# A change to a kernel

A Trainium2 kernel in raw Bass. Each change is traced through the code before it is run; then its result is given, and at the end why.

## The inputs

From the reference program:

~~~python
kernel_name = 'mk_xattn_seq_d4_seqx_r8_4ece1c'
~~~

The reference program's inputs, by name, type and shape:

~~~text
x: float32 [4, 256, 160]
ctx_768: float32 [4, 512, 96]
L0_xattn_Wq: float32 [160, 160]
L0_xattn_Wk: float32 [96, 160]
L0_xattn_Wv: float32 [96, 160]
L0_xattn_Wo: float32 [160, 160]
L0_xattn_bo: float32 [160]
L1_xattn_n1_g: float32 [160]
L1_xattn_n1_b: float32 [160]
L1_xattn_q1: float32 [160, 160]
L1_xattn_k1: float32 [160, 160]
L1_xattn_v1: float32 [160, 160]
L1_xattn_o1_w: float32 [160, 160]
L1_xattn_o1_b: float32 [160]
L1_xattn_n2_g: float32 [160]
L1_xattn_n2_b: float32 [160]
L1_xattn_q2: float32 [160, 160]
L1_xattn_k2: float32 [96, 160]
L1_xattn_v2: float32 [96, 160]
L1_xattn_o2_w: float32 [160, 160]
L1_xattn_o2_b: float32 [160]
L1_xattn_n3_g: float32 [160]
L1_xattn_n3_b: float32 [160]
L1_xattn_ff_w1: float32 [160, 1280]
L1_xattn_ff_b1: float32 [1280]
L1_xattn_ff_w2: float32 [640, 160]
L1_xattn_ff_b2: float32 [160]
L2_xattn_Wq: float32 [160, 160]
L2_xattn_Wk: float32 [96, 160]
L2_xattn_Wv: float32 [96, 160]
L2_xattn_Wq_ca: float32 [4, 160]
L2_xattn_Wk_ca: float32 [96, 160]
L2_xattn_Wv_ca: float32 [96, 160]
L2_xattn_Wout: float32 [160, 160]
L2_xattn_b_out: float32 [160]
L3_xattn_n1_g: float32 [160]
L3_xattn_n1_b: float32 [160]
L3_xattn_q1: float32 [160, 160]
L3_xattn_k1: float32 [160, 160]
L3_xattn_v1: float32 [160, 160]
L3_xattn_o1_w: float32 [160, 160]
L3_xattn_o1_b: float32 [160]
L3_xattn_n2_g: float32 [160]
L3_xattn_n2_b: float32 [160]
L3_xattn_q2: float32 [160, 160]
L3_xattn_k2: float32 [96, 160]
L3_xattn_v2: float32 [96, 160]
L3_xattn_o2_w: float32 [160, 160]
L3_xattn_o2_b: float32 [160]
L3_xattn_n3_g: float32 [160]
L3_xattn_n3_b: float32 [160]
L3_xattn_ff_w1: float32 [160, 1280]
L3_xattn_ff_b1: float32 [1280]
L3_xattn_ff_w2: float32 [640, 160]
L3_xattn_ff_b2: float32 [160]
~~~

## The kernel

This version passes the check below. Parts that the changes do not touch are left out, as marked.

~~~python
from contextlib import ExitStack
import numpy as np
import concourse.bass as bass
from concourse import mybir
F32 = mybir.dt.float32
FR = mybir.dt.float32r
ALU = mybir.AluOpType
ACT = mybir.ActivationFunctionType
AX = mybir.AxisListType
B, SQ, D = 4, 256, 160
SK, C = 512, 96
P = 128
TQ = SQ // P
DH = D // 2
FF = 4 * D
FC = FF // P
NCA = 4
NENC = SK - NCA
EPS = 1e-5
ATT = {
    0: dict(kind="cross", H=20, dh=8, sr=32, nq=SQ, nk=SK, hps=2, hpm=1),
    1: dict(kind="self", H=20, dh=8, sr=32, nq=SQ, nk=SQ, hps=2, hpm=2),
    2: dict(kind="cross", H=20, dh=8, sr=32, nq=SQ, nk=SK, hps=2, hpm=1),
    3: dict(kind="enc", H=8, dh=20, sr=64, nq=SQ, nk=NENC, hps=2, hpm=1),
    4: dict(kind="ca", H=8, dh=20, sr=64, nq=C, nk=SQ, hps=2, hpm=2),
    5: dict(kind="self", H=20, dh=8, sr=32, nq=SQ, nk=SQ, hps=2, hpm=2),
    6: dict(kind="cross", H=20, dh=8, sr=32, nq=SQ, nk=SK, hps=2, hpm=1),
}
PHASES = [(0,), (1,), (2,), (4, 3), (5,), (6,)]
WARM_UP = 4
LAST_WARM = 4
LAST_FEED = ("ff3", B - 1)
N_CONST = 8
N_BANK = 7
N_P = 8
RING = 4
RUN = 1
PV_LAG = 2
FIRST_W = 3
K_LEAD = 4
TAIL = 40
BG_LEAD = 11
M_LEAD = 8
W_MAIN = {"q0": (0, 160), "o0": (160, 320), "q3": (320, 480), "o3": (480, 640)}
W_BLOCK = {"qkv": (0, 480), "o1": (480, 640), "q2": (640, 800), "o2": (800, 960)}
W_CTX = {0: (0, 320), 3: (320, 640), "ca": (640, 960)}
BIAS = {0: 0, 1: 1, 2: 2, "ff1": 3, 3: 4, 5: 5, 6: 6, "ff3": 7}
LNS = {1: 0, 2: 1, "ff1": 2, 5: 3, 6: 4, "ff3": 5}
PHASE = {u: ph for ph, us in enumerate(PHASES) for u in us}
def instance(u, b):
    return B * PHASE[u] + b
def chunk_rows(nk, c):
    return min(P, nk - P * c)
def of(u):
    return P // ATT[u]["sr"]
def half(u, h):
    return h % of(u) // (of(u) // 2)
def same_half(u, qd):
    hs = range(4 * qd, 4 * qd + 4)
    return [[h for h in hs if half(u, h) == k] for k in range(2)]
def runs(u):
    n_c = -(-ATT[u]["nk"] // P)
    return [list(range(c, min(c + RUN, n_c))) for c in range(0, n_c, RUN)]
def items_of(u, qd):
    a, tiles = ATT[u], q_tiles(u)
    per = [[(t, rows, hs[i:i + a["hpm"]]) for i in range(0, 2, a["hpm"]) for t, rows in tiles] for hs in same_half(u, qd)]
    return [item for both in zip(per[1], per[0]) for item in both]
def q_tiles(u):
    return [(t, P) for t in range(TQ)] if ATT[u]["nq"] == SQ else [(TQ, ATT[u]["nq"])]
def merge(one, other):
    out, j = [], 0
    for i, s in enumerate(one):
        out.append(s)
        while j < (i + 1) * len(other) // len(one):
            out.append(other[j])
            j += 1
    return out + other[j:]
def ctx_keys(u, b):
    s = []
    for pair in range(2):
        s += [("kv_proj", u, b, t) for t in (2 * pair, 2 * pair + 1)]
        s += [("k_tr", u, b, pair, gg) for gg in range(3 if ATT[u]["sr"] == 32 else 2)]
    return s
def queries(u, b):
    return [("q_proj", u, b)] + [("q_tr", u, b, gg) for gg in range(3 if ATT[u]["sr"] == 32 else 2)]
def normed(tag, b):
    return [("ln", tag, b), ("norm", tag, b), ("h_tr", tag, b)]
def before(ph, b):
    if ph == 0:
        return [[("ctx_tr", b)] + ctx_keys(0, b), [("h_tr", 0, b)] + queries(0, b)]
    if ph in (1, 4):
        u = PHASES[ph][0]
        return [normed(u, b) + [("qkv_proj", u, b, t) for t in range(TQ)] + [("k_tr", u, b, 0, gg) for gg in range(3)]
                + [("q_tr", u, b, gg) for gg in range(3)]]
    if ph == 3:
        return [[("ca_q", b), ("q_tr", 4, b, 0)] + ctx_keys(3, b) + [("ca_kv", b), ("x_keys", b), ("k_tr", 4, b, 0, 0), ("k_tr", 4, b, 0, 1)],
                [("h_tr", 3, b)] + queries(3, b)]
    u = PHASES[ph][0]
    return [normed(u, b) + queries(u, b), ctx_keys(u, b)]
def behind(ph, b):
    def output(u):
        return [("x_bias", u, b)] + [("o_nat", u, b, i) for i in range(3)] + [("o_tr", u, b), ("o_proj", u, b)]
    def feed(tag):
        first = [("ln", tag, b), ("x_bias", tag, b), ("norm", tag, b), ("f_tr", tag, b)]
        if (tag, b) == LAST_FEED:
            return first + [(kind, tag, b, i) for i in range(3) for kind in ("ff_g", "ff_a")] + [("ff_o", tag, b)]
        return (first + [("ff_g", tag, b, i) for i in range(3)] + [("gelu", tag, b)]
                + [("ff_a", tag, b, i) for i in range(3)] + [("ff_o", tag, b)])
    if ph == 3:
        return [("x_bias", 3, b), ("o_nat", 3, b, 0), ("o_tr", 3, b), ("c_o", b), ("o_proj", 3, b)]
    steps = output(PHASES[ph][0])
    return steps + feed("ff1") if ph == 2 else steps + feed("ff3") + [("store", b)] if ph == 5 else steps
def last_rows(b):
    return [("o_nat", 4, b, 0), ("c_tr", b), ("c_q", b), ("c_s", b), ("c_norm", b), ("c_p", b)]
def rounded_weights(k):
    return [(kind, k, part) for part in range(2) for kind in ("w_in", "w_high", "w_low")]
def plan():
    quads, slots, span = [], [], []
    for ph, us in enumerate(PHASES):
        for b in range(B):
            first = len(slots)
            for u in us:
                a = ATT[u]
                n_c = -(-a["nk"] // P)
                for qd in range(a["H"] // 4):
                    n, start = len(quads), len(slots)
                    for c in range(n_c):
                        for k, heads in enumerate(same_half(u, qd)):
                            slots.append(dict(n=n, u=u, b=b, c=c, heads=heads, last=c == n_c - 1 and k == 1))
                    quads.append(dict(n=n, b=b, u=u, qd=qd, start=start, n_c=n_c, first=start == first, slots=list(range(start, len(slots))),
                                      items=items_of(u, qd)))
            span.append((first, len(slots)))
    due = {}
    def put(s, rank, step):
        due[step] = (s, rank, len(due))
    for q in quads:
        n, s0 = q["n"], q["start"]
        w = FIRST_W if q["first"] else len(quads[n - 1]["slots"])
        hi = s0 - M_LEAD
        lo = hi - w
        m = len(q["items"])
        if ATT[q["u"]]["sr"] == 32:
            put(lo - K_LEAD, 0, ("kdma", n))
        for i in range(m):
            put(lo + (i * w) // m, 1, ("max", n, i))
        put(hi, 2, ("negm", n))
        put(hi, 3, ("mtr", n))
        for i, cs in enumerate(runs(q["u"])):
            last = max(s for s in q["slots"] if slots[s]["c"] == cs[-1])
            put(last + PV_LAG, 2, ("pv", n, i))
        put(q["slots"][-1] + PV_LAG, 3, ("oev", n))
    total = len(slots)
    lead = M_LEAD + FIRST_W + K_LEAD + 1
    stages = [[], [], [], []]
    def spread(lo, hi, steps):
        for i, step in enumerate(steps):
            put(lo + i * max(hi - lo, 1) / len(steps), 4, step)
    stages[2].append(([("ctx_tr", b) for b in range(B)], [rounded_weights(0)]))
    spread(span[0][1], span[3][1], rounded_weights(0))
    for k in range(len(PHASES) * B):
        ph, b = divmod(k, B)
        lists = before(ph, b)
        spread(span[k - 1][0] - lead if k else -80, span[k][0] - lead, spread_lists(lists))
        first = [("k_tr", 0, 0, 1, 2), ("q_tr", 0, 0, 2)] if k == 1 else []
        stages[k % 2].append((first, lists))
        last = {u: [q["n"] for q in quads if q["b"] == b and q["u"] == u][-1] for u in PHASES[ph]}
        until = span[k + 1][1] if k + 1 < len(span) else total + TAIL
        if ph == 3:
            spread(quads[last[4]]["slots"][-1] + PV_LAG + 1, span[k][1], last_rows(b))
            stages[2].append(([("oev", last[4])], [last_rows(b)]))
        spread(span[k][1] + PV_LAG + 1 - BG_LEAD, until, behind(ph, b))
        stages[3 if k == len(PHASES) * B - 1 else 2].append(([("oev", last[PHASES[ph][-1]])], [behind(ph, b)]))
        if (ph, b) == (3, B - 1):
            stages[2].append(([], [rounded_weights(1)]))
            spread(span[k][1], span[k + 2][1], rounded_weights(1))
    for s in range(total):
        put(s, -1, ("st", s))
    order, place = simulate(quads, slots, due, stages)
    return order, place, quads, slots
def takes_buffer(step):
    kind = step[0]
    if kind in ("kv_proj", "qkv_proj", "k_tr", "x_keys"):
        u, b = (4, step[1]) if kind == "x_keys" else step[1:3]
        last = kind == "k_tr" and step[4] == (1 if ATT[u]["sr"] == 64 else 2)
        return "ks", (u, b, step[3] // 2 if kind == "kv_proj" else step[3] if kind == "k_tr" else 0), last
    if kind in ("w_in", "w_high", "w_low"):
        return "gate", step[1:], kind == "w_low"
    if kind in ("ff_g", "gelu", "ff_a", "ff_o"):
        return None if step[1:3] == LAST_FEED else ("gate", step[2], kind == "ff_o")
    if kind == "ca_q" or kind == "q_tr" and step[1] == 4:
        return "qs_ca", step[1] if kind == "ca_q" else step[2], kind == "q_tr"
    if kind in ("q_proj", "q_tr") and step[1] == 3:
        return "qs_enc", step[2], kind == "q_tr" and step[3] == 1
    if kind in ("c_tr", "c_q", "c_s", "c_norm", "c_p", "c_o") or kind == "o_nat" and step[1] == 4:
        return "c", step[2 if kind == "o_nat" else 1], kind == "c_o"
    return None
def ring_places(quads):
    own = [q["n"] for q in quads if ATT[q["u"]]["sr"] == 32]
    return {n: (i % RING, i // RING, own[i - RING] if i >= RING else None) for i, n in enumerate(own)}
def spread_lists(lists):
    return merge(*lists) if len(lists) == 2 else lists[0]
def cost(step, quads):
    kind = step[0]
    act = lambda *ns: [("act", sum(60 + 0.834 * n for n in ns))]
    dve = lambda *ns: [("dve", sum(60 + 1.05 * n for n in ns))]
    f32 = lambda n: 1.67 * n
    if kind in ("kdma", "max", "negm", "mtr", "pv", "oev", "st"):
        q = [q for q in quads if step[1] in q["slots"]][0] if kind == "st" else quads[step[1]]
        u = q["u"]
        a = ATT[u]
        nq, nk, groups = a["nq"], a["nk"], 4 * a["sr"] // P
    elif kind in ("kv_proj", "k_tr", "q_tr", "q_proj", "qkv_proj", "o_nat") and len(step) > 2:
        a = ATT[step[1]]
        n_g = a["H"] * a["sr"] // P
    if kind == "kdma":
        return 0, [("dma", 2600)]
    if kind == "low":
        return 0, dve(*{"kv_proj": [160], "qkv_proj": [160, 160], "q_proj": [320], "ca_q": [160], "f_tr": [256, 256]}[step[1][0]])
    if kind == "max":
        rows = a["hpm"] * nk
# ... lines 221 to 227 left out
    if kind == "pv":
        return len(runs(u)[step[2]]) * nq * 1.57, []
    if kind == "oev":
        return 0, act(nq)
    if kind in ("k_tr", "q_tr"):
        if step[1] == 4 and kind == "q_tr":
            return 4 * TR, act(4 * C)
        n = min(2, n_g - 2 * step[-1])
        return 2 * n * TR, act(n * SQ)
    if kind == "o_nat":
        n = len(parts_of(step[1], step[3]))
        return n * TR, dve(4 * n, 32 * n, LINK)
    if kind in ("ff_g", "ff_a"):
        n = min(2, FC - 2 * step[3])
        return n * 4 * 107, (act if kind == "ff_g" else dve)(*n * [SQ])
    return {
        "ctx_tr": (4 * TR, act(32, 512)), "kv_proj": (f32(320), act(320, 160)),
        "q_proj": (f32(640), act(640)), "qkv_proj": (f32(960), act(320, 320, 160)),
        "h_tr": (4 * TR, act(256, 256)), "f_tr": (4 * TR, act(512)), "o_tr": (4 * TR, act(256, 256)),
        "o_proj": (f32(640), dve(320)), "ln": (0, [("dve", 760), ("pool", 910)]), "norm": (0, dve(200, 200) if step[1] not in ("ff1", "ff3") else dve(160, 160, 160, 160, 128)),
        "w_in": (0, [("dma", 3000)]), "w_high": (0, act(FC * SQ)), "w_low": (0, dve(FC * SQ)),
        "x_bias": (0, [("pool", 821)]), "x_keys": (0, act(640, 320) + dve(320)),
        "gelu": (0, [("act", 3700)]), "ff_o": (f32(10 * D), dve(320)), "ca_q": (f32(160), act(320)),
        "ca_kv": (350, dve(32, 32, 160)), "c_tr": (2 * TR, act(96, 96)), "c_q": (f32(4 * 96), act(96, 96)),
        "c_s": (f32(64), dve(32, 32) + act(32)), "c_norm": (0, dve(32, 8, 32)), "c_p": (f32(256), act(256)), "c_o": (f32(512), dve(256, 256)),
        "store": (0, []),
    }[kind]
LINK = 60
TR = 109
HANDOFF = 210
MODE = 95
ENTER = {"rows": 195, "full": 195, "columns": 92}
STALL = 60
DMA_LATENCY = 2000
HORIZON = 12000
PATIENCE = 800
OTHERS = 0.1
def read_out(q):
    if q["qd"] or q["b"] < 2 and PHASE[q["u"]] == 0:
        return []
    ph, b = divmod(instance(q["u"], q["b"]) - 2, B)
    if q["u"] == 4:
        return [("o_nat", 4, b, 0)] if ph == 3 else []
    u = PHASES[ph][-1]
    return [("o_nat", u, b, 0 if u == 3 else 2)]
def simulate(quads, slots, due, stages):
    streams = [[("st", s) for s in range(len(slots))], [], [], []]
    places = ring_places(quads)
    for q in quads:
        n = q["n"]
        streams[1] += [("kdma", n)] * (n in places) + [("max", n, i) for i in range(len(q["items"]))] + [("negm", n)]
        streams[2].append(("mtr", n))
        streams[3] += [("pv", n, i) for i in range(len(runs(q["u"])))] + [("oev", n)]
    last_of, last_quad = {}, {}
    for q in quads:
        last_quad[instance(q["u"], q["b"])] = q
    for step in due:
        if step[0] in ("k_tr", "q_tr"):
            last_of[step[:3]] = step
    pv_of = {}
    for q in quads:
        for i, cs in enumerate(runs(q["u"])):
            for s in q["slots"]:
                if slots[s]["c"] in cs:
                    pv_of[s] = ("pv", q["n"], i)
    def free(step, k):
        if k < 0:
            return []
        q = last_quad[k]
        if step[0] == "k_tr" and ATT[q["u"]]["sr"] == 32:
            return [("max", q["n"], len(q["items"]) - 1)]
        return [("oev", q["n"])]
    def needs(step):
        if step[0] == "q_tr" and step[1] == 4:
            return data_needs(step) + ([("oev", max(q["n"] for q in quads if q["u"] == 4 and q["b"] == step[2] - 2))] if step[2] >= 2 else [])
        return data_needs(step) + (free(step, instance(4 if step[0] == "x_keys" else step[1], step[1 if step[0] == "x_keys" else 2])
                                        - (2 if step[0] == "k_tr" else 3))
                                   if step[0] in ("kv_proj", "qkv_proj", "x_keys", "k_tr", "q_tr") else [])
    def data_needs(step):
        kind = step[0]
        if kind == "kdma":
            q = quads[step[1]]
            before = places[q["n"]][2]
            return [last_of["k_tr", q["u"], q["b"]]] + ([("st", quads[before]["slots"][-1])] if before is not None else [])
        if kind == "max":
            q = quads[step[1]]
            return [last_of["q_tr", q["u"], q["b"]], ("kdma", q["n"]) if q["n"] in places else last_of["k_tr", q["u"], q["b"]]]
        if kind == "negm":
            return [("max", step[1], len(quads[step[1]]["items"]) - 1)] + ([("mtr", step[1] - 1)] if step[1] else [])
# ... lines 317 to 321 left out
        if kind == "pv":
            cs = runs(quads[step[1]]["u"])[step[2]]
            return ([("st", max(s for s in quads[step[1]]["slots"] if slots[s]["c"] == cs[-1]))]
                    + ([("oev", step[1] - 1)] if step[1] and step[2] == 0 else []))
        if kind == "oev":
            return [("pv", step[1], len(runs(quads[step[1]]["u"])) - 1)] + read_out(quads[step[1]])
        if kind == "kv_proj":
            return [("ctx_tr", step[2])]
        if kind == "k_tr":
            u, b, pr = step[1:4]
            return [("x_keys", b)] if u == 4 else [("low", ("qkv_proj", u, b, 1))] if ATT[u]["kind"] == "self" else [("low", ("kv_proj", u, b, 2 * pr + 1))]
        if kind == "q_tr":
            u, b = step[1:3]
            return [("low", ("ca_q", b) if u == 4 else ("qkv_proj", u, b, 1) if ATT[u]["kind"] == "self" else ("q_proj", u, b))]
        if kind in ("q_proj", "qkv_proj"):
            return [("h_tr", step[1], step[2])]
        if kind == "o_tr":
            return [("o_nat", step[1], step[2], i) for i in range(1 if step[1] == 3 else 3)]
        if kind == "o_proj":
            return [("c_o", step[2]) if step[1] == 3 else ("o_tr", *step[1:]), ("x_bias", *step[1:])]
        if kind == "h_tr":
            tag, b = step[1:]
            return [("norm", tag, b)] if tag in LNS else [("ff_o", "ff1", b)] if tag == 3 else []
        if kind in ("ln", "x_bias"):
            return [(*ROWS_FROM[step[1]], step[2])] if step[1] else []
        if kind == "norm":
            return [("ln", *step[1:])]
        if kind == "low":
            return [step[1]]
        if kind == "f_tr":
            return [("norm", *step[1:])] + ([("ff_o", "ff3", B - 2)] if step[1:] == LAST_FEED else [])
        if kind in ("ff_g", "ff_a"):
            return [("low", ("f_tr", *step[1:3])), ("w_low", 0 if step[1] == "ff1" else 1, 1)]
        if kind == "gelu":
            return [("ff_g", *step[1:], i) for i in range(3)]
        if kind == "ff_o":
            return [("ff_a", *step[1:], i) for i in range(3)]
        if kind == "x_keys":
            return [("ff_o", "ff1", step[1])]
        if kind == "ca_kv":
            return [("ctx_tr", step[1])] + ([("c_o", step[1] - 2)] if step[1] >= 2 else [])
        chain = {"c_tr": ("o_nat", 4, step[1], 0), "c_q": ("c_tr", step[1]), "c_s": ("c_q", step[1]),
                 "c_norm": ("c_s", step[1]),
                 "c_p": ("c_norm", step[1]), "c_o": ("c_p", step[1]), "store": ("ff_o", "ff3", step[1])}
        return [chain[kind]] if kind in chain else []
    info = {}
    def facts(step):
        if step not in info:
            pe, after = cost(step, quads)
            side = None
            if step[0] == "st":
                side = half(slots[step[1]]["u"], slots[step[1]]["heads"][0])
            if step[0] == "max":
                side = half(quads[step[1]]["u"], quads[step[1]]["items"][step[2]][2][0])
            shape = "rows" if step[0] in ("st", "max") else "columns" if step[0] == "pv" else "full"
            info[step] = (needs(step), pe, after, shape, side, takes_buffer(step), due.get(step, (-10**6, 0, 0)), banks_of(step))
        return info[step]
    class State:
        def __init__(self, other=None):
            self.past = other.past if other else {}
            self.done = dict(other.done) if other else {}
            self.heads = list(other.heads) if other else [0] * len(streams)
            self.stage = list(other.stage) if other else [0] * len(stages)
            self.chains = [[list(c) for c in a] for a in other.chains] if other else [[] for _ in stages]
            self.low = list(other.low) if other else []
            self.held = dict(other.held) if other else {}
            self.clock = dict(other.clock) if other else dict(pe=0, act=0, dve=0, pool=0, dma=0)
# ... lines 389 to 392 left out
        def at(self, step):
            return self.done[step] if step in self.done else self.past.get(step)
        def firsts(self):
            for p, queue in enumerate(stages):
                if (all(c[1] == len(c[0]) for c in self.chains[p]) and self.stage[p] < len(queue)
                        and all(self.at(x) is not None for x in queue[self.stage[p]][0])):
# ... lines 399 to 403 left out
            for p, chains in enumerate(self.chains):
                for j, (c, at) in enumerate(chains):
                    if at < len(c):
                        yield c[at], ("chain", p, j)
            for step in self.low:
                yield step, ("low", step)
        def choices(self):
            out = []
            for step, home in list(self.firsts()):
                need, pe, _, shape, side, lock, rank, banks = facts(step)
                times = [self.at(x) for x in need]
                if None in times or lock and self.held.get(lock[0]) not in (None, lock[1]):
                    continue
                start = max(times, default=0)
# ... lines 418 to 426 left out
                        continue
                    ready = [x for x in open_at if x[0] <= max(start, seen)]
                    t, bank = max(ready) if ready else min(open_at)
                    start = max(start, t)
                key = (max(start, seen), rank) if pe else (max(start, self.clock["pe"]), (-10**6, 0, 0))
                out.append((key, start, free, home, step, bank))
            return out
        def take(self, choice):
            _, start, free, home, step, bank = choice
            _, pe, after, shape, side, lock, _, _ = facts(step)
            if home[0] == "stream":
                self.heads[home[1]] += 1
            elif home[0] == "chain":
                self.chains[home[1]][home[2]][1] += 1
            else:
                self.low.remove(step)
            if lock:
                self.held[lock[0]] = None if lock[2] else lock[1]
            t = start
            if pe:
                begin = max(start + (STALL if start > free - 100 and shape != "columns" else 0), free)
                self.mode, t = shape, begin + pe
                if shape == "rows":
                    self.lanes[side], self.clock["pe"] = t, begin + (pe / 2 if step[0] == "st" else 0)
                else:
                    self.lanes, self.clock["pe"] = [t, t], t
                self.work += pe / 2 if shape == "rows" else pe
            for eng, ns in after:
                t = self.clock[eng] = max(t + HANDOFF, self.clock[eng]) + ns
                self.work += OTHERS * ns
            self.done[step] = t + (DMA_LATENCY if step[0] in ("kdma", "w_in") else HANDOFF)
            if step[0] in LOW:
                self.low.append(("low", step))
            if bank is not None:
                self.banks[bank] = ("low", step) if step[0] in LOW else step
        def worth(self, choice):
            ahead = State(self)
            begin = max(self.lanes)
            ahead.take(choice)
            while max(ahead.lanes) < begin + HORIZON:
                left = ahead.choices()
                if not left:
                    break
                ahead.take(min(left, key=lambda c: c[0]))
            return (ahead.work - self.work) / (max(ahead.lanes) - begin)
    state, order, place = State(), [], {}
    while True:
        left = state.choices()
        if not left:
            return order, place
        best = min(left, key=lambda c: c[0])
        if facts(best[4])[1]:
            first = {}
            for c in sorted(left, key=lambda c: c[0]):
                if facts(c[4])[1] and c[0][0] <= best[0][0] + PATIENCE:
                    first.setdefault(facts(c[4])[3], c)
            if len(first) > 1:
                best = max(first.values(), key=state.worth)
        state.take(best)
        state.past.update(state.done)
        state.done = {}
        order.append(best[4])
        if best[5] is not None:
            place[best[4]] = best[5]
SPARE = {"ctx_tr", "kv_proj", "k_tr", "q_proj", "q_tr", "qkv_proj", "o_nat", "o_tr", "o_proj", "h_tr", "ff_g", "ff_a",
         "ff_o", "f_tr", "ca_q", "ca_kv", "c_tr", "c_q", "c_s", "c_p", "c_o", "mtr"}
BANKED = SPARE | {"st", "max"}
def banks_of(step):
    return range(N_BANK) if step[0] in BANKED else ()
LOW = {"kv_proj", "qkv_proj", "q_proj", "ca_q", "f_tr"}
SIGNALS = {
    "negm_ready": {"negm"},
    "out_full": {"pv_last"}, "out_taken": {"oev"}, "k_high": {"kv_proj", "x_keys", "qkv_proj"}, "x_split": {"x_keys"},
    "q_high": {"q_proj", "ca_q"}, "f_high": {"f_tr"}, "up_high": {"w_high"}, "up_ready": {"w_low"}, "x_biased": {"x_bias"}, "var_ready": {"ln"},
    "rstd_ready": {"ln"}, "xn_ready": {"norm"}, "gate_ready": {"gelu"}, "c_exp": {"c_s"}, "c_probs": {"c_norm"},
}
ROWS_FROM = {1: ("o_proj", 0), 2: ("o_proj", 1), "ff1": ("o_proj", 2), 3: ("ff_o", "ff1"), 5: ("o_proj", 3),
             6: ("o_proj", 5), "ff3": ("o_proj", 6)}
def parts_of(u, i):
    if u == 4:
        return [(qd, 0, C) for qd in range(2)]
    if u == 3:
        return [(qd, t, P) for t in range(TQ) for qd in range(2)]
    return [(qd, i, P) for qd in range(4)] if i < 2 else [(4, t, P) for t in range(TQ)]
def build(nc, io):
    order, place, quads, slots = plan()
    value, seen, turn, uses = {}, {}, {}, N_BANK * [0]
    for step in order:
# ... lines 515 to 517 left out
        for name, by in SIGNALS.items():
            if kinds & by:
                seen[name] = seen.get(name, 0) + 1
                value[name, step] = seen[name]
        if step[0] in BANKED:
            turn[step] = (place[step], uses[place[step]])
            uses[place[step]] += 1
    with ExitStack() as ctx:
        def sb(name, shape, dt=F32):
            return ctx.enter_context(nc.sbuf_tensor(name, shape, dt))
        def sem(name):
            return ctx.enter_context(nc.semaphore(name))
        pv_ps = ctx.enter_context(nc.psum_tensor("pv_ps", [P, 512], F32))
        bank_ps = [ctx.enter_context(nc.psum_tensor(f"bank_ps{i}", [P, 512], F32)) for i in range(N_BANK)]
# ... lines 532 to 543 left out
        identr = sb("identr", [P, P], FR)
        spread = sb("spread", [C, SQ])
        kmask = sb("kmask", [DH, 2, 32])
        vmask = sb("vmask", [32, D])
        halfpow = sb("halfpow", [P, TQ])
        def two(name, shape, dt=F32):
            return B // 2 * [sb(f"{name}{i}", shape, dt) for i in range(2)]
        def three(name, shape, dt=F32):
            return [sb(f"{name}{i}", shape, dt) for i in range(3)]
# ... lines 553 to 597 left out
        S = {name: sem(name) for name in SIGNALS}
# ... lines 599 to 603 left out
        s_ident, s_wc = sem("ident_in"), sem("context_weights_in")
        s_ca = [sem(f"last_rows_in{b}") for b in range(B)]
        s_blk = [sem(f"block_weights{i}") for i in range(2)]
        s_used = sem("probs_used")
# ... lines 608 to 619 left out
        def side(u, h):
            k = half(u, h)
            return slice(64 * k, 64 * k + 64)
        def key_op(n, h):
            u, b = quads[n]["u"], quads[n]["b"]
            g = h // of(u)
            if n in places:
                return ring[side(u, h), places[n][0], h % 2, :]
            if u == 4:
                return (kca[b][:, g, :] if g < 2 else kdense[b][:, 4, (g - 2) * SQ:(g - 1) * SQ])[side(u, h), :]
            return kdense[b][side(u, h), g, :]
        def query_rows(u, b, h):
            return query_op(u, b)[side(u, h), h // of(u), :]
        used_after, count = {}, 0
        for step in order:
            if step[0] == "pv":
                for s in quads[step[1]]["slots"]:
                    if slots[s]["c"] in runs(quads[step[1]]["u"])[step[2]]:
                        if slots[s]["last"]:
                            used_after[s] = (S["out_full"], step[1] + 1)
                        else:
                            count += 1
                            used_after[s] = (s_used, count)
        def query_op(u, b):
            return qTc[b] if ATT[u]["kind"] == "ca" else qT[instance(u, b) % 3]
        def new_sums(step):
            if step[0] not in ("kv_proj", "qkv_proj") or step[3]:
                return None
            k = instance(step[1], step[2])
            if k < 3 or ATT[step[1]]["dh"] == ATT[PHASES[(k - 3) // B][0]]["dh"]:
                return None
            return k
        sums_set = {}
        for step in order:
            if new_sums(step) is not None:
                sums_set[new_sums(step)] = len(sums_set) + 1
        def values(u, b):
            return (v20 if ATT[u]["dh"] == 8 else v8)[instance(u, b) % 3]
        def ends(tag, b):
            return b == B - 1 and tag in (6, "ff3")
        def hidden(tag, b):
            return hT_in[b]
        def natural(tag, b):
            return out_natural(tag, b) if tag in ("ff1", "ff3") else nat_in[b][:, :, :]
        def out_hidden(tag, b):
            return hT_in[B - 1] if ends(tag, b) else hT_out
        def out_natural(tag, b):
            return nat_end if ends(tag, b) else nat_out[:, :, :]
        def biased(tag, b):
            return nat_in[B - 2] if ends(tag, b) else xb
        def gate_of(tag, b):
            return gate_end if ends(tag, b) else gate
        def moments(tag, b):
            i = 2 if tag in ("ff1", "ff3") and not ends(tag, b) else b % 2
            return stats[i], mv[i], rstd[i]
        def taken(eng, step):
            b, k = turn[step]
            eng.wait_ge(bank_taken[b], k + 1)
        def query_stack(u, b):
            return qs20[b] if ATT[u]["sr"] == 32 else qs8
        def block_in(eng, u, b):
            eng.wait_ge(s_blk[0 if u in (1, 2) else 1], 64)
        def wts(name, lo=0, hi=None):
            a, b = W_BLOCK[name]
            return slice(a + lo, a + hi if hi is not None else b)
        def context_in(sp, b):
            sp.dma_start(ctx_n[b], io["ctx"][b].rearrange("(t r) c -> r t c", r=P)).then_inc(s_in[b], 16)
        def rows_in(sp, b):
            sp.dma_start(x[b][:, :, :], io["x"][b].rearrange("(t r) d -> r t d", r=P)).then_inc(s_x[b], 16)
        with nc.Block() as block:
            @block.sync
            def _(sp):
                def block_weights(k):
                    sp.dma_start(wb[:, :, :], io["w_blk"][k % 2]).then_inc(s_blk[k], 16)
                    for dst, src in ((wd, "w_down"), (wbc, "w_blkc")):
                        sp.dma_start(dst[:, :], io[src][k % 2]).then_inc(s_blk[k], 16)
                    sp.dma_start(ff_ln[:, :, :], io["ff_ln"][k:k + 1].broadcast_to([P, 2, D])).then_inc(s_blk[k], 16)
                def last_rows_in(b):
                    sp.dma_start(ca_n[b][:, :], io["ctx"][b][NENC:SK, :]).then_inc(s_ca[b], 16)
                context_in(sp, 0)
# ... lines 700 to 709 left out
                for dst, src in ((lncols, "lncols"), (kmask, "kmask")):
                    sp.dma_start(dst[:, :, :], io[src]).then_inc(s_w, 16)
                for dst, src in ((cols, "cols"), (wqca, "w_qca"), (spread, "spread"), (vmask, "vmask")):
                    sp.dma_start(dst[:, :], io[src]).then_inc(s_w, 16)
                for b in range(2):
                    last_rows_in(b)
                block_weights(0)
                sp.wait_ge(s_zero, 1)
                for step in order:
                    if step[0] == "kdma":
                        n = step[1]
                        u, b, qd = quads[n]["u"], quads[n]["b"], quads[n]["qd"]
                        a = ATT[u]
                        taken(sp, [s for s in order if s[0] == "k_tr" and s[1] == u and s[2] == b][-1])
                        at, _, before = places[n]
                        if before is not None:
                            at_b, k = turn["st", quads[before]["slots"][-1]]
                            sp.wait_ge(bank_full[at_b], k + 1)
                        for j in range(4):
                            rows = slice(32 * j, 32 * j + 32)
                            sp.dma_start(ring[rows, at, j % 2, 0:a["nk"]].bitcast(F32),
                                         kdense[b][rows, qd, 0:a["nk"]].bitcast(F32)).then_inc(ring_in[at], 16)
                    elif step == ("ff_o", "ff1", B - 1):
                        taken(sp, step)
                        block_weights(1)
                    elif step[0] == "w_in":
                        _, k, part = step
                        if part:
                            sp.wait_ge(S["up_ready"], value["up_ready", ("w_low", k, part - 1)])
                        elif k:
                            taken(sp, ("o_proj", 3, B - 1))
                        else:
                            for b in range(1, B):
                                taken(sp, ("ctx_tr", b))
                        sp.dma_start(gate_cols, io["w_up"][k, part]).then_inc(s_up, 16)
                    elif step[0] == "ca_q" and step[1] + 2 < B:
                        taken(sp, step)
                        last_rows_in(step[1] + 2)
                    elif step[0] == "store":
                        b = step[1]
                        taken(sp, ("ff_o", "ff3", b))
                        sp.dma_start(io["out"][b].rearrange("(t r) d -> r t d", r=P), x[b][:, :, :]).then_inc(s_out, 16)
                sp.wait_ge(s_out, 16 * B)
            @block.tensor
            def _(pe):
                def take(step):
                    b, k = turn[step]
                    if k:
                        pe.wait_ge(bank_taken[b], k)
                    return bank_ps[b], bank_full[b]
                def two_part(out, lhs, rhs):
                    pe.matmul(out, lhs[:, 0, :], rhs[:, 0, :], start=True, stop=False)
                    return pe.matmul(out, lhs[:, 1, :], rhs[:, 1, :], start=False, stop=True)
                def keep_clock(n):
                    for _ in range(n):
                        pe.matmul(pv_ps[:, :], ident[:, :], probs[:, N_P - 1, :], start=True, stop=True)
                pe.wait_ge(s_warm, 1)
                for _ in range(WARM_UP):
                    pe.matmul(bank_ps[0][:, :], probs[:, 0, 0:P], probs[:, 0, :], start=True, stop=True)
                for step in order:
                    kind = step[0]
                    if kind == "st":
                        s = step[1]
                        sl = slots[s]
                        n, u, b, c = sl["n"], sl["u"], sl["b"], sl["c"]
                        a = ATT[u]
                        if s == quads[n]["start"]:
                            taken(pe, ("mtr", n))
# ... lines 778 to 784 left out
                    elif kind == "max":
# ... lines 786 to 789 left out
                        if i == 0:
                            last = [s for s in order if s[0] == "q_tr" and s[1] == u and s[2] == b][-1]
                            taken(pe, last)
                            if n in places:
                                pe.wait_ge(ring_in[places[n][0]], 64 * (places[n][1] + 1))
# ... lines 795 to 815 left out
                    elif kind == "pv":
# ... lines 817 to 824 left out
                        if k == 0 and qd == 0:
                            last = [s for s in order if s[0] in ("kv_proj", "qkv_proj", "x_keys") and
                                    (s[1:3] == (u, b) if s[0] != "x_keys" else (u == 4 and s[1] == b))][-1]
                            pe.wait_ge(S["k_high"], value["k_high", last])
                            if instance(u, b) in sums_set:
                                pe.wait_ge(s_sums, sums_set[instance(u, b)])
                        for s in mine:
                            c = slots[s]["c"]
                            kr = chunk_rows(a["nk"], c)
                            for i, h in enumerate(slots[s]["heads"]):
                                j = h % 4
                                v = values(u, b)[0:kr, c + (4 if u == 4 else 0), h, :]
                                mm = pe.matmul(pv_ps[32 * j:32 * j + a["dh"] + 1, 0:a["nq"]], v,
                                               probs[0:kr, s % N_P, i * a["nq"]:(i + 1) * a["nq"]],
                                               start=(c == 0), stop=(c == n_c - 1), tile_position=(0, 32 * j))
                            if slots[s]["last"]:
                                mm.then_inc(S["out_full"], 1)
                            else:
                                mm.then_inc(s_used, 1)
                    elif kind == "ctx_tr":
                        b = step[1]
                        bank, full = take(step)
# ... lines 847 to 852 left out
                    elif kind == "kv_proj":
                        _, u, b, t = step
                        bank, full = take(step)
                        if t == 0:
                            taken(pe, ("ctx_tr", b))
                            if (u, b) == (0, 0):
                                pe.wait_ge(s_wc, 16)
# ... lines 860 to 924 left out
                    elif kind == "qkv_proj":
# ... lines 926 to 930 left out
                        two_part(bank[:, 0:480], hT_in[b][:, :, ts], wb[:, :, wts("qkv")]).then_inc(full, 1)
                    elif kind == "ca_q":
                        b = step[1]
                        bank, full = take(step)
                        pe.wait_ge(s_ca[b], 16)
                        pe.matmul(bank[0:C, 0:D], ca_n[b][:, :], wqca[:, :], start=True, stop=True).then_inc(full, 1)
                    elif kind == "q_tr":
# ... lines 938 to 942 left out
                        else:
                            taken(pe, ("ca_q", b) if u == 4 else ("q_proj", u, b))
                        ng = ATT[u]["H"] // of(u)
                        nq = ATT[u]["nq"]
# ... lines 947 to 952 left out
                    elif kind == "o_nat":
                        _, u, b, i = step
                        bank, full = take(step)
                        last = [q["n"] for q in quads if q["u"] == u and q["b"] == b][-1]
                        pe.wait_ge(S["out_taken"], last + 1)
                        for k, (qd, t, rows) in enumerate(parts_of(u, i)):
                            src = oTc[b][:, qd, :] if u == 4 else oT[b][:, qd, t * P:(t + 1) * P]
# ... lines 960 to 987 left out
                    elif kind in ("ff_g", "ff_a"):
                        _, tag, b, i = step
                        bank, full = take(step)
                        taken(pe, ("f_tr", tag, b))
                        pe.wait_ge(S["up_ready"], value["up_ready", ("w_low", 0 if tag == "ff1" else 1, 1)])
                        for k, m in enumerate(range(2 * i, min(2 * i + 2, FC))):
                            lo = (FF if kind == "ff_g" else 0) + m * P
# ... lines 995 to 1035 left out
                    elif kind == "c_p":
                        b = step[1]
                        bank, full = take(step)
                        pe.wait_ge(S["c_probs"], value["c_probs", ("c_norm", b)])
                        pe.matmul(bank[0:32, 0:SQ], cs[:, :], spread[:, :], start=True, stop=True).then_inc(full, 1)
                    elif kind == "c_o":
                        b = step[1]
# ... lines 1043 to 1046 left out
            def filled(eng, step):
                b, k = turn[step]
                eng.wait_ge(bank_full[b], k + 1)
                return bank_ps[b], bank_taken[b]
            def high_slots(stack, t0, t1, rows, dh, which):
                step = 2 * dh if which == "k" else dh
                v = stack[0:rows, t0:t1, :, 0:3 * dh].rearrange("p t h (s d) -> p (t h) s d", s=3)
                return v[:, :, 0:3:2, :] if which == "k" else v[:, :, 0:2, :]
            @block.scalar
            def _(act):
                def split_high(stack, t0, t1, rows, dh, which, src):
                    out = high_slots(stack, t0, t1, rows, dh, which)
                    n = (t1 - t0) * (D // dh)
                    v = src.rearrange("p (h d) -> p h d", d=dh).unsqueeze(2).broadcast_to([rows, n, 2, dh])
                    return nc.scalar.activation(out, v, ACT.Copy)
# ... lines 1062 to 1069 left out
                for step in order:
# ... lines 1071 to 1075 left out
                    if kind == "st":
# ... lines 1077 to 1083 left out
                        nc.scalar.activation(probs[0:kr, s % N_P, 0:w], bank[0:kr, 0:w], ACT.Exp,
                                             scale=float(a["dh"]) ** -0.5).then_inc(free, 1)
                    elif kind == "oev":
                        n = step[1]
                        u, b, qd = quads[n]["u"], quads[n]["b"], quads[n]["qd"]
# ... lines 1089 to 1199 left out
            def _(dve):
# ... lines 1201 to 1209 left out
                def link(ins):
                    links[0] += 1
                    ins.then_inc(dve_link, 1)
                    dve.wait_ge(dve_link, links[0])
                def split_low(stack, t0, t1, rows, dh, which, src):
                    lo = dh if which == "k" else 2 * dh
                    high = stack[0:rows, t0:t1, :, 0:dh].rearrange("p t h d -> p (t h) d").bitcast(F32)
                    out = stack[0:rows, t0:t1, :, lo:lo + dh].rearrange("p t h d -> p (t h) d")
                    return nc.vector.tensor_tensor(out, src.rearrange("p (h d) -> p h d", d=dh), high, ALU.subtract)
                def step_low(step):
# ... lines 1220 to 1238 left out
                    else:
                        _, u, b = step
                        dve.wait_ge(S["q_high"], value["q_high", step])
                        ins = split_low(query_stack(u, b), 0, TQ, P, ATT[u]["dh"], "q", bank[:, 0:TQ * D])
                    ins.then_inc(done, 1)
                for step in order:
                    kind = step[0]
# ... lines 1246 to 1267 left out
                    elif kind == "mtr":
# ... lines 1269 to 1273 left out
                        q = query_op(u, b)[:, g0:g1, :].rearrange("p g q -> p (g q)")
                        nc.vector.tensor_tensor(q, bank[:, 0:(g1 - g0) * nq], q.bitcast(F32), ALU.add).then_inc(done, 1)
                    elif kind == "low":
                        step_low(step[1])
                    elif kind == "w_low":
                        _, k, part = step
                        dve.wait_ge(S["up_high"], value["up_high", ("w_high", k, part)])
                        if part == 0:
                            ins = nc.vector.tensor_tensor(up[:, 1, :], gate_cols, up[:, 0, :].bitcast(F32), ALU.subtract)
# ... lines 1283 to 1320 left out
                    elif kind == "o_nat":
# ... lines 1322 to 1334 left out
                        if u == 3:
                            for t in range(TQ):
                                ins = nc.vector.tensor_tensor(nat[:, t, 0:D].rearrange("p (h d) -> p h d", d=dh),
                                                              v[:, 8 * t:8 * t + 8, 0:dh], inv[:, 8 * t:8 * t + 8, :], ALU.mult)
                            ins.then_inc(done, 1)
                        elif u == 4 or i < 2:
                            nc.vector.tensor_tensor(out, v[:, :, 0:dh], inv, ALU.mult).then_inc(done, 1)
                        else:
                            for t in range(TQ):
                                ins = nc.vector.tensor_tensor(nat[:, t, P:D].rearrange("p (h d) -> p h d", d=dh),
                                                              v[:, 4 * t:4 * t + 4, 0:dh], inv[:, 4 * t:4 * t + 4, :], ALU.mult)
                            ins.then_inc(done, 1)
                    elif kind in ("o_proj", "ff_o"):
                        _, u, b = step
                        bank, done = filled(dve, step)
                        dve.wait_ge(S["x_biased"], value["x_biased", ("x_bias", u, b)])
                        nc.vector.tensor_tensor(x[b][:, :, :].rearrange("p t d -> p (t d)"), bank[:, 0:TQ * D],
                                                biased(u, b)[:, :, :].rearrange("p t d -> p (t d)"), ALU.add).then_inc(done, 1)
                    elif kind == "ff_a":
                        _, tag, b, i = step
# ... lines 1355 to 1359 left out
                        for k, m in enumerate(range(2 * i, min(2 * i + 2, FC))):
                            c = (0 if tag == "ff1" else 2 * FC) + m
                            g = gate_of(tag, b)[:, m, :]
                            ins = nc.vector.scalar_tensor_tensor(out=g, in0=bank[:, k * SQ:(k + 1) * SQ],
                                                                 scalar=cols[:, c:c + 1], in1=g,
                                                                 op0=ALU.add, op1=ALU.mult)
                        ins.then_inc(done, 1)
                    elif kind == "ca_kv":
                        b = step[1]
# ... lines 1369 to 1371 left out
                        for i in range(2):
                            nc.vector.tensor_tensor(kbd[b][:, i, :].rearrange("p (h k) -> p h k", h=8),
                                                    bank[0:DH, 8 * i:8 * i + NCA].unsqueeze(1).broadcast_to([DH, 8, NCA]),
                                                    kmask[:, i, :].rearrange("p (h k) -> p h k", h=8), ALU.mult)
                        nc.vector.tensor_tensor(vbd[b][:, :], bank[0:32, 64:64 + D], vmask[:, :], ALU.mult).then_inc(done, 1)
                    elif kind == "c_s":
                        bank, done = filled(dve, step)
# ... lines 1379 to 1381 left out
                        link(nc.vector.tensor_reduce(cmax[:, :], v, AX.X, ALU.max))
                        nc.vector.tensor_tensor(cv, v, spread_h, ALU.subtract).then_inc(done, 1)
                    elif kind == "c_norm":
                        cv = cs[:, :].rearrange("p (h k) -> p h k", h=8)
# ... lines 1386 to 1390 left out
                    elif kind == "c_o":
# ... lines 1392 to 1394 left out
                        hv = hT_out[0:DH, :, :].rearrange("p i q -> p (i q)")
                        nc.vector.tensor_tensor(hv, bank[0:DH, :], hv, ALU.add).then_inc(done, 1)
            @block.gpsimd
            def _(pool):
# ... lines 1399 to 1440 left out
def kernel(**inputs):
# ... lines 1442 to 1451 left out
    def halves(a):
        return a.reshape(2, DH, -1).transpose(1, 0, 2)
    def rows(a):
        return np.concatenate([a, np.zeros((P - a.shape[0], *a.shape[1:]), a.dtype)])
# ... lines 1456 to 1479 left out
    io = {k: nc.dram_tensor("in_" + k, v.shape, mybir.dt.from_np(v.dtype), kind="ExternalInput").ap() for k, v in arrays.items()}
    io["out"] = nc.dram_tensor("out_rows", (B, SQ, D), F32, kind="ExternalOutput").ap()
# ... lines 1482 to 1485 left out
~~~

## The check

Each version is built for the chip and then run in the instruction-level simulator with its race detector on. The run must end, and the outputs must be finite and agree with the reference within bounds. A version can fail by a data race, a semaphore race, a deadlock, NaN or inf, wrong values, a read of memory that it has not written, or a refusal by the build. The simulator fills memory that was never written with NaN and refuses most reads of bytes that still belong to an earlier tile.

## Change 1, to the kernel above

~~~diff
--- before.py
+++ after.py
@@ -30,6 +30,7 @@
 WARM_UP = 4
 LAST_WARM = 4
 LAST_FEED = ("ff3", B - 1)
+BLOCK_AT = [(0, 1), (4, 0)]
 N_CONST = 8
 N_BANK = 7
 N_P = 8
@@ -155,8 +156,6 @@
     def spread(lo, hi, steps):
         for i, step in enumerate(steps):
             put(lo + i * max(hi - lo, 1) / len(steps), 4, step)
-    stages[2].append(([("ctx_tr", b) for b in range(B)], [rounded_weights(0)]))
-    spread(span[0][1], span[3][1], rounded_weights(0))
     for k in range(len(PHASES) * B):
         ph, b = divmod(k, B)
         lists = before(ph, b)
@@ -169,10 +168,11 @@
             spread(quads[last[4]]["slots"][-1] + PV_LAG + 1, span[k][1], last_rows(b))
             stages[2].append(([("oev", last[4])], [last_rows(b)]))
         spread(span[k][1] + PV_LAG + 1 - BG_LEAD, until, behind(ph, b))
-        stages[3 if k == len(PHASES) * B - 1 else 2].append(([("oev", last[PHASES[ph][-1]])], [behind(ph, b)]))
-        if (ph, b) == (3, B - 1):
-            stages[2].append(([], [rounded_weights(1)]))
-            spread(span[k][1], span[k + 2][1], rounded_weights(1))
+        weights = [rounded_weights(BLOCK_AT.index((ph, b)))] if (ph, b) in BLOCK_AT else []
+        for steps in weights:
+            spread(span[k][1], span[k + 1][1], steps)
+        loaded = [("ctx_tr", i) for i in range(B)] if (ph, b) == BLOCK_AT[0] else []
+        stages[3 if k == len(PHASES) * B - 1 else 2].append(([("oev", last[PHASES[ph][-1]])] + loaded, [behind(ph, b)] + weights))
     for s in range(total):
         put(s, -1, ("st", s))
     order, place = simulate(quads, slots, due, stages)
@@ -259,6 +259,7 @@
 ENTER = {"rows": 195, "full": 195, "columns": 92}
 STALL = 60
 DMA_LATENCY = 2000
+BLOCK_LATENCY = 5000
 HORIZON = 12000
 PATIENCE = 800
 OTHERS = 0.1
@@ -352,6 +353,10 @@
             return [("norm", *step[1:])] + ([("ff_o", "ff3", B - 2)] if step[1:] == LAST_FEED else [])
         if kind in ("ff_g", "ff_a"):
             return [("low", ("f_tr", *step[1:3])), ("w_low", 0 if step[1] == "ff1" else 1, 1)]
+        if kind in ("w_in", "w_high", "w_low"):
+            if kind == "w_in":
+                return [("w_low", step[1], 0) if step[2] else ("oev", max(q["n"] for q in quads if (PHASE[q["u"]], q["b"]) == BLOCK_AT[step[1]]))]
+            return [("w_in" if kind == "w_high" else "w_high", *step[1:])]
         if kind == "gelu":
             return [("ff_g", *step[1:], i) for i in range(3)]
         if kind == "ff_o":
@@ -454,7 +459,7 @@
             for eng, ns in after:
                 t = self.clock[eng] = max(t + HANDOFF, self.clock[eng]) + ns
                 self.work += OTHERS * ns
-            self.done[step] = t + (DMA_LATENCY if step[0] in ("kdma", "w_in") else HANDOFF)
+            self.done[step] = t + ({"kdma": DMA_LATENCY, "w_in": BLOCK_LATENCY}.get(step[0], HANDOFF))
             if step[0] in LOW:
                 self.low.append(("low", step))
             if bank is not None:
@@ -742,9 +747,9 @@
                             for b in range(1, B):
                                 taken(sp, ("ctx_tr", b))
                         sp.dma_start(gate_cols, io["w_up"][k, part]).then_inc(s_up, 16)
-                    elif step[0] == "ca_q" and step[1] + 2 < B:
-                        taken(sp, step)
-                        last_rows_in(step[1] + 2)
+                    elif step[0] == "low" and step[1][0] == "ca_q" and step[1][1] + 2 < B:
+                        taken(sp, step[1])
+                        last_rows_in(step[1][1] + 2)
                     elif step[0] == "store":
                         b = step[1]
                         taken(sp, ("ff_o", "ff3", b))
~~~

### Trace

1. The hunks in order.
 - `BLOCK_AT = [(0, 1), (4, 0)]` is a new constant.
 - `plan` loses the first entry of `stages[2]`, which held `rounded_weights(0)`, and its `spread`.
 - `plan` also loses the entry that carried `rounded_weights(1)` after (3, B-1). Both lists now ride as a second chain beside `behind(ph, b)`, and at (0,1) the entry also requires all four `ctx_tr`. This touches the order of `w_in`, `w_high` and `w_low`, hence `gate_cols`, `up`, `s_up`, `up_high` and `up_ready`.
 - `BLOCK_LATENCY = 5000` is a new model constant.
 - `data_needs` gets entries for the three weight kinds.
 - `take` picks the finish time from a dict.
 - The sync queue issues `last_rows_in(b+2)` at `("low", ("ca_q", b))` instead of at `("ca_q", b)`. This touches `ca_n` and `s_ca`.

2. Indices of `BLOCK_AT`. (0,1) is k=1 and gives `rounded_weights(0)`. (4,0) is k=16 and gives `rounded_weights(1)`. For k=1, `spread(span[1][1], span[2][1], ...)` exists; for k=16, `span[17]` exists out of 24. Every weight step gets one `due` entry and one chain. For other k, `weights` is `[]` and the entry equals the old one. At k=23 stage list 3 is used and `weights` is empty. No step is lost or doubled.

3. Can the planner stall and return a short order? The k=1 entry in `stages[2]` needs `ctx_tr` 0 to 3. `ctx_tr(2)` heads the k=2 list in `stages[0]`, and `ctx_tr(3)` the k=3 list in `stages[1]`. Those lists open when the k=0 and k=1 lists finish. For instances 0 and 1, `free(step, k)` is asked with -3 or -2, -2 or -1, all negative, so it returns `[]`. None of these steps needs anything from `stages[2]`. `read_out` for phase 0 with b below 2 is empty, so `oev` of instance 1 does not need an `o_nat` either. Instance 2 needs `o_nat` of instance 0, whose entry carries no `loaded` term. Instance 3 needs `o_nat` of instance 1, which sits in the k=1 entry and follows `ctx_tr(3)`; `ctx_tr(3)` heads its list and does not need instance 3. No cycle forms.

4. New needs. `w_in(k,0)` needs the `oev` of the greatest quad with `(PHASE, b) == BLOCK_AT[k]`. For (0,1) that is the last quad of unit 0, b=1; for (4,0) the last of unit 5, b=0. The entry itself already requires the same `oev`. `w_in(k,1)` needs `("w_low", k, 0)`, `w_high` needs `w_in` and `w_low` needs `w_high`, with the same two indices. `rounded_weights` yields in, high, low for part 0 and then part 1, so each need stands earlier in its own chain. `at` consults `past` too, so a step moved there is still found. Closed.

5. The `gate` lock. `w_in` takes `("gate", (k, part))` and `w_low` releases it. Can a feed-forward block hold `gate` while the weights wait? The companion chain at k=1 is `output(0)` and at k=16 is `output(5)`: `x_bias`, `o_nat`, `o_tr`, `o_proj`. None of these takes `gate`. `firsts` opens an entry only when `all(c[1] == len(c[0]) ...)`, so ff1 of phase 2 (k=8 on) starts after k=1 has ended, and ff3 of phase 5 (k=20 on) after k=16. ff1 at B-1 (k=11) ended before. The last feed is in list 3 and needs `w_low(1,1)`.

6. Sync waits for k=0: `taken(sp, ("ctx_tr", b))` for b=1, 2, 3. These must precede `w_in(0,0)` in `order`, or the sync queue might wait for something behind it. The `loaded` list makes all four `ctx_tr` earlier. `bank_taken` is reached by an engine at an earlier place in `order`, so no wait points forward.

7. Sync waits for k=1: `taken(sp, ("o_proj", 3, B - 1))`. That step ends the k=15 entry, and k=16 opens only after that entry is complete. Hence it is earlier in `order`. `w_in(1,1)` waits `up_ready` at `value["up_ready", ("w_low", 1, 0)]`. The values are counted over the new order: 1 and 2 for k=0, 3 and 4 for k=1. The DVE reaches `w_low(1,0)` before that point, so the wait can be met.

8. Does the k=1 block overwrite `up` or `gate` while ff1 still reads them? PE reads `up` in `ff_g` and `ff_a` of ff1, and `ff_o("ff1", 3)` reads `gate`. `h_tr(3, 3)` needs `ff_o("ff1", 3)`, and `o_proj(3, 3)` follows through the residual rows: DVE performs both additions, the later at `o_proj(3,3)`. The sync engine waits for that one's bank before the DMA, and the Trainium skill states that PE matmuls complete in program order. The reads therefore end before `gate_cols` is written. `w_high` rewrites `up` only after that transfer; its `s_up` wait lies in unprinted lines and the diff leaves it alone.

9. Does the new companion chain touch the bytes of `gate_cols`? Its declaration is left out. Its model cost is `FC * SQ` = 1280 elements, the width of `gate` (5 x 256). The three `ctx_tr` waits fit three context tiles of 4 x 96 = 384, together 1152 floats, lying in the same bytes; they are consumed before the load. Printed uses in `o_proj` are `x`, `xb` or `nat_in`, and a bank; `o_nat` writes `nat`. Nothing printed puts these in `gate`. This stays the one place that cannot be fully closed.

10. `w_in` reuse within a block: `w_low` reads `gate_cols` after `up_high`, thus after the ACT read. `w_in(k,1)` waits `up_ready`, so both readers of part 0 are finished. DMA completion order is not relied upon, since the second load is issued after the first was consumed.

11. `last_rows_in`. `take` puts `("low", step)` in `self.low`, and its selection is appended to `order`, so `("low", ("ca_q", 0))` and `("low", ("ca_q", 1))` occur. The test `step[1][1] + 2 < B` admits b=0 and 1, giving loads 2 and 3. `taken(sp, step[1])` looks up `turn[("ca_q", b)]`, which exists as `ca_q` is in `BANKED`. The DVE low step releases that bank after `bank_full`, so PE's read of `ca_n[b]` is over before `ca_n[b+2]`, the same tile, is written.

12. Could the later issue place fall behind `ca_q(2)`, with PE waiting `s_ca[2] >= 16`? `ca_q` takes the `qs_ca` lock and `q_tr(4, b)` releases it, and `q_tr` needs the low of `ca_q`. So low(ca_q 0) and q_tr(4,0) before ca_q(2), and low(ca_q 1) and q_tr(4,1) before ca_q(3), is forced: k=12 and k=14 share one list of `stages`, k=13 and k=15 the other, and an entry opens only when the one before it in its list is finished. Load 2 precedes `ca_q(2)`, and by the same chain load 3 precedes `ca_q(3)`. `s_ca` is one semaphore per b with one 16 increment each, so no two loads share a count.

13. The changed order gives new banks and ring timing. `turn`, `value`, `seen` and `used_after` are all recomputed from `order`, so PE, ACT, DVE and sync waits follow it. `BLOCK_LATENCY` and the dict alter only modelled time, with `kdma` still 2000.

14. Weighing: no printed wait points forward and no printed write loses its ordering. The riskiest access is the `w_in(1,0)` write to `gate_cols`, closed by the wait on `("o_proj", 3, B - 1)` and the entry order. The residue is hidden aliasing beside the new parallel chain. The forecast is a pass.

Verdict before the run: it passes the check (chance of passing: 83 in 100).

### Result

The version passed the check. It also gave the right result on a Trainium2 chip.

## Why change 1 passed

A near version deadlocked:

~~~text
DeadlockException: Deadlock detected!
simulate(): machine quiescent with 9 timeline(s) still parked — deadlock:
  Core 0: PE waits for SP, SP waits for ACT, ACT waits for PE.
  Core 0: PE is stuck at I-4435 (EventSemaphore, just before kernel.py:805): ring_in0 (Sem130) is 768 and must be >= 832. SP I-372 (DMACopy, kernel.py:735) would add 16, but comes 2 instructions after I-369, where SP is stuck; 51 more instructions would add to it.
  Core 0: SP is stuck at I-369 (DMACopy, kernel.py:703): bank_taken3 (Sem126) is 125 and must be >= 126. ACT I-11832 (Activation, kernel.py:1187) would add 1, but comes 2 instructions after I-11829, where ACT is stuck; 183 more instructions would add to it.
[cut]
~~~

From that version to this one:

~~~diff
--- before.py
+++ after.py
@@ -748,7 +748,7 @@
                                 taken(sp, ("ctx_tr", b))
                         sp.dma_start(gate_cols, io["w_up"][k, part]).then_inc(s_up, 16)
-                    elif step[0] == "ca_q" and step[1] + 2 < B:
-                        taken(sp, step)
-                        last_rows_in(step[1] + 2)
+                    elif step[0] == "low" and step[1][0] == "ca_q" and step[1][1] + 2 < B:
+                        taken(sp, step[1])
+                        last_rows_in(step[1][1] + 2)
                     elif step[0] == "store":
                         b = step[1]
~~~

The place that could break is the sync wait before `last_rows_in`. `taken(sp, ("ca_q", b))` waits until the bank of `ca_q` has been released. `ca_q` is in `LOW`, so by the cost model and `step_low` the last reader is the later step `("low", ("ca_q", b))`; its own branch is not printed.

The near version waited at the place of `ca_q`, so SP waited for work that stands later in `order`. A `kdma` between the two places was then held back. This version waits at the `low` step: `elif step[0] == "low" and step[1][0] == "ca_q"`.

The message fits. PE lacks ring loads: `ring_in0` is 768 = 64 x 12 and 832 = 64 x 13 is needed. SP stands at the copy of `last_rows_in` (line 698 of the first kernel, moved down by 5 to kernel.py:703) with `bank_taken3` at 125 of 126, two instructions before the load that PE needs. The ring has 100 such increments per slot; 48 are done, which leaves the named one and 51 more.

The message names ACT as the next to add to `bank_taken3`, while the cost model puts the low part on DVE. The cut text does not settle that link. The rule comes from the code and the message: an in-order queue must not wait for a release placed later in `order` than work it still owes, when that release cannot come until that work is done.

The trace in hindsight. The forecast was right. Steps 11 and 12 decided it: they follow `taken(sp, step[1])` to the low step and show that loads 2 and 3 still precede `ca_q(2)` and `ca_q(3)`. Step 12 tests only whether the new place is too late. That the old place was too early, with a `kdma` caught behind it, is not seen, and step 14 names the `gate_cols` write as riskiest. Step 9 rests on the undeclared bytes of `gate_cols`, step 8 on an unprinted `s_up` wait, and step 11 on the unprinted declaration of `ca_n` and the unprinted `ca_q` branch. The pass with the race detector settles the aliasing doubt of step 9 for this order in the simulator.

To carry over. When a planned order changes in a kernel with in-order queues, check for each queue wait that the step which performs the release, here the `low` part and not the matmul, stands no later in the order than the wait, and which loads stand between them.
